# A change to a kernel

A Trainium2 kernel in Tile for eight cores. Each change is traced through the code before it is run; then its result is given, and at the end why.

## The inputs

From the reference program:

~~~python
kernel_name = 'mk_adj_ffn_d2_adj_r2_a02c66'
~~~

The reference program's inputs, by name, type and shape, before any split over the cores:

~~~text
x: bfloat16 [128, 64, 128]
adj: bfloat16 [128, 64, 64]
L0_gnn_W: bfloat16 [128, 128]
L0_gnn_a: bfloat16 [256, 1]
L0_ffn_Wr: bfloat16 [128, 8]
L0_ffn_W1s: bfloat16 [128, 512]
L0_ffn_b1s: bfloat16 [512]
L0_ffn_W2s: bfloat16 [512, 128]
L0_ffn_b2s: bfloat16 [128]
L0_ffn_W1p: bfloat16 [8, 128, 512]
L0_ffn_b1p: bfloat16 [8, 512]
L0_ffn_W2p: bfloat16 [8, 512, 128]
L0_ffn_b2p: bfloat16 [8, 128]
L1_gnn_W_t: bfloat16 [128, 128]
L1_gnn_b_t: bfloat16 [128]
L1_gnn_W_h: bfloat16 [128, 128]
L1_gnn_theta: bfloat16 [128, 128]
L1_ffn_Wg: bfloat16 [128, 8]
L1_ffn_bg: bfloat16 [8]
L1_ffn_W1: bfloat16 [8, 128, 256]
L1_ffn_b1: bfloat16 [8, 256]
L1_ffn_W2: bfloat16 [8, 256, 128]
L1_ffn_b2: bfloat16 [8, 128]
~~~

## The kernel

This version passes the check below. Lines that stand in the diff are not repeated here, as marked.

~~~python
from contextlib import ExitStack
from concourse import mybir
from concourse.masks import make_identity
BF = mybir.dt.bfloat16
F32 = mybir.dt.float32
ACT = mybir.ActivationFunctionType
ALU = mybir.AluOpType
# ... lines 8 to 15 stand in the diff
    return {"x": (ax, None, None), "adj": (ax, None, None)}
class Weaver:
    HOP = 0.16
    def __init__(self):
# ... lines 20 to 30 stand in the diff
            t = max(t, self.free[e]) + d
# ... lines 32 to 48 stand in the diff
            except StopIteration:
                st.remove(s)
                continue
# ... lines 52 to 58 stand in the diff
    return 0.067 + 0.00052 * n
def ac(n, sb=0):
    return 0.144 + 0.000833 * n - (0 if sb else 0.0)
def pe(n):
# ... lines 63 to 80 stand in the diff
        def pmt(shape, dt):
            return pm.tile(shape, dt, name="mm")
        x_v = ins["x"].rearrange("(k b) t d -> (b t) k d", b=2)
        adj_v = ins["adj"].rearrange("(k b) i j -> (b i) k j", b=2)
        adj_b = ins["adj"].rearrange("(k b) i j -> b i k j", b=2)
        x_sb = cst([128, 8, D], BF, "x")
        adj_sb = cst([128, 8, 64], BF, "adj")
        A_bd = cst([128, 8, 128], BF, "Abd")
        W_sb = cst([128, D], BF, "W0")
        a_sb = cst([128, 2], BF, "a0")
        Wr_sb = cst([128, 8], BF, "Wr")
        b1raw = cst([52, 128], BF, "b1raw")
        b2cat = cst([9, D], BF, "b2cat")
        W1 = cst([128, 9, 512], BF, "W1")
        W2 = cst([128, 9, 4, D], BF, "W2")
        G3 = cst([128, 3, D], BF, "G3")
        bt = cst([1, D], BF, "bt")
        Wg_sb = cst([128, 8], BF, "Wg")
        bg = cst([1, 8], BF, "bg")
        b2r = cst([9, D], BF, "b2r")
        V1 = cst([128, 8, 256], BF, "V1")
        V2 = cst([128, 8, 2, D], BF, "V2")
        nc.gpsimd.memset(b2r[:], -1.0)
        nc.gpsimd.memset(A_bd[:], 0.0)
        def ldx(eng, g):
            k0, n = g
            eng.dma_start(x_sb[:, k0:k0 + n, :], x_v[:, k0:k0 + n, :])
        def lda(eng, g):
            k0, n = g
            eng.dma_start(adj_sb[:, k0:k0 + n, :], adj_v[:, k0:k0 + n, :])
        ldx(nc.sync, GA)
        nc.scalar.dma_start(W_sb[:], ins["L0_gnn_W"][:, :])
        lda(nc.sync, GA)
        nc.scalar.dma_start(a_sb[:], ins["L0_gnn_a"].rearrange("(c f) o -> f (c o)", c=2))
        ldx(nc.sync, GB)
        nc.sync.dma_start(adj_sb[:, 2:8, :], adj_v[:, 2:8, :])
        for b in range(2):
            q = slice(b * 64, b * 64 + 64)
            nc.sync.dma_start(A_bd[q, :, q], adj_b[b])
        nc.sync.dma_start(Wr_sb[:], ins["L0_ffn_Wr"][:, :])
        nc.sync.dma_start(b1raw[0:32, :], ins["L0_ffn_b1p"].rearrange("e (c f) -> (e c) f", c=4))
        nc.sync.dma_start(b1raw[32:36, :], ins["L0_ffn_b1s"].rearrange("(c f) -> c f", c=4))
        nc.sync.dma_start(b1raw[36:52, :], ins["L1_ffn_b1"].rearrange("e (c f) -> (e c) f", c=2))
        def lde(e):
            w1 = ins["L0_ffn_W1s"][:, :] if e == 8 else ins["L0_ffn_W1p"][e, :, :]
            w2 = ins["L0_ffn_W2s"] if e == 8 else ins["L0_ffn_W2p"][e, :, :]
            nc.sync.dma_start(W1[:, e, :], w1)
# ... lines 128 to 134 stand in the diff
        nc.sync.dma_start(b2cat[8:9, :], ins["L0_ffn_b2s"].rearrange("(o d) -> o d", o=1))
        for i, nm in enumerate(["theta", "W_t", "W_h"]):
            nc.sync.dma_start(G3[:, i, :], ins["L1_gnn_" + nm][:, :])
        nc.sync.dma_start(bt[:], ins["L1_gnn_b_t"].rearrange("(o d) -> o d", o=1))
        nc.sync.dma_start(Wg_sb[:], ins["L1_ffn_Wg"][:, :])
        nc.sync.dma_start(bg[:], ins["L1_ffn_bg"].rearrange("(o d) -> o d", o=1))
        nc.sync.dma_start(b2r[0:8, :], ins["L1_ffn_b2"][:, :])
        nc.scalar.preload_act_table_set("natural_log_exp_and_others")
        ident = cst([128, 128], BF, "ident")
        make_identity(nc, ident[:])
        eps6 = cst([128, 1], F32, "eps6")
        nc.vector.memset(eps6[:], 1e-6)
        eps5 = cst([128, 1], F32, "eps5")
        nc.vector.memset(eps5[:], 1e-5)
        ones1 = cst([1, 128], BF, "ones1")
        nc.vector.memset(ones1[:], 1.0)
        onec = cst([128, 1], BF, "onec")
        nc.vector.memset(onec[:], 1.0)
        P_bd = cst([128, 8, 128], BF, "Pbd")
        nc.vector.memset(P_bd[:], 0.0)
        mhalf = cst([128, 8], F32, "mhalf")
        nc.gpsimd.memset(mhalf[:], -0.5)
        tie = cst([128, 8], F32, "tie")
        nc.gpsimd.iota(tie[:], pattern=[[1, 8]], base=0, channel_multiplier=0, allow_small_or_imprecise_dtypes=True)
        nc.gpsimd.tensor_scalar(tie[:], tie[:], -TIE, None, op0=ALU.mult)
        mT = [cst([9, 8, 128], BF, f"mT{i}") for i in range(2)]
        W = Weaver()
        b1T = cst([128, 52], F32, "b1T")
        wa = cst([128, 2, 64], BF, "wa")
        nWh = cst([128, D], BF, "nWh")
        bgt = cst([128, 8], F32, "bgt")
        AT = cst([128, 8, 128], BF, "AT")
        ladj = cst([128, 8, 64], F32, "ladj")
        xn = {}
        xT = {}
        for i in "abcd":
            xn[i] = cst([128, 8, D], BF, f"xn{i}")
            xT[i] = cst([128, 8, 128], BF, f"xT{i}")
        stt = cst([128, 4, 8, 6], F32, "stats")
        mvt = cst([128, 4, 8, 2], F32, "mv")
        rst = cst([128, 4, 8], F32, "rstd")
        nb = cst([128, 4, 8], F32, "nb")
        x1 = cst([128, 8, D], F32, "x1")
        x2 = cst([128, 8, D], F32, "x2")
        x2m = cst([128, 8, D], F32, "x2m")
# ... lines 180 to 185 stand in the diff
            WT = cst([128, 128], BF, "WT")
            nc.vector.tensor_copy(WT[:], WT_ps[:])
            wa_ps = pmt([128, 2], F32)
            nc.tensor.matmul(wa_ps[:], lhsT=WT[:], rhs=a_sb[:], start=True, stop=True)
            nc.vector.tensor_copy(wa[:], wa_ps[:].unsqueeze(2).to_broadcast([128, 2, 64]))
        def prep_b1():
# ... lines 192 to 217 stand in the diff
            ends = []
            for k in range(k0, k0 + n):
                w = xeng[(k - k0) % len(xeng)]
                if w == "a":
                    nc.scalar.activation(xn[l][:, k, :], src[:, k, :], ACT.Identity, scale=rst[:, li, k:k + 1], bias=nb[:, li, k:k + 1])
                    ends.append(W.go(("A", 0.39)))
                else:
                    eng = nc.vector if w == "v" else nc.gpsimd
                    eng.tensor_scalar(xn[l][:, k, :], src[:, k, :], mvt[:, li, k, 0:1], rst[:, li, k:k + 1],
# ... lines 227 to 286 stand in the diff
                yield W.go(("A", ac(m)))
                nc.vector.tensor_scalar(e, e, 1.0, None, op0=ALU.add)
                yield W.go(("D", d2(m)))
                nc.vector.reciprocal(e, e)
                yield W.go(("D", 0.07 + 0.00625 * m))
                for b in range(2):
# ... lines 293 to 315 stand in the diff
        nrm = cst([128, 8], F32, "nrm")
        def adjnorm():
            nc.vector.tensor_reduce(nrm[:], adj_sb[:], axis=AX.X, op=ALU.add)
            yield W.go(("D", 0.6))
            nc.scalar.activation(nrm[:], nrm[:], ACT.Ln, bias=eps6[:])
            nc.scalar.activation(nrm[:], nrm[:], ACT.Exp, scale=-0.5)
# ... lines 322 to 344 stand in the diff
        mkb = [cst([128, 8, 8], BF, f"mkb{i}") for i in range(2)]
        cc_t = cst([128, 8], F32, "cc")
        dd_t = cst([128, 8, 8], F32, "dd")
# ... lines 348 to 484 stand in the diff
        ex_t = cst([128, 8, D], F32, "ex")
        pre_t = cst([128, 8, D], F32, "pre")
# ... lines 487 to 537 stand in the diff
            ev = every[:].rearrange("p r k d -> p r (k d)")
            with tc.collective(replica_groups=[list(range(8))], shared_outs=[ev], sems=1) as cc:
                (recv,) = cc.sems
                inc = cc.remote_dma_broadcast_einops(ev, yo[:, k0:k0 + n, :].rearrange("p k d -> p (k d)"), remote_sem=recv, repeat="R p f -> S p R f")
                cc.wait_inc(recv, inc, acquire=[ev])
            for r in range(8):
                nc.sync.dma_start(out_v[:, r, k0:k0 + n, :], every[:, r, :, :])
        def ex(i, g):
# ... lines 546 to 561 stand in the diff
~~~

## The check

Each version is built for the chip and then run in the instruction-level simulator with its race detector on. The run must end, and the outputs must be finite and agree with the reference within bounds. A version can fail by a data race, a semaphore race, a deadlock, NaN or inf, wrong values, a read of memory that it has not written, or a refusal by the build. The simulator fills memory that was never written with NaN and refuses most reads of bytes that still belong to an earlier tile. Tile gives a tile its slot at its first write; tiles of one tag take their slots in the order in which the code first writes them, while other ready work may be reordered; a deadlock over slots is found when the kernel is built. The race detector takes semaphore waits and drains, with what follows from them, as order. Queue order serves between TensorE's matmuls and transposes, except in the row-tile case below; on another engine it does not order a compute instruction's write after an earlier compute instruction's read, whatever the distance. It also counts as data races, when nothing orders them, two engines on one PSUM bank and 32-partition quadrant, reads included; two matmuls from different row tiles of one tiling mode into one bank and quadrant; and two Pool instructions in which different Q7 cores both read or both write the same 16 partitions, the cores being counted from each operand's start partition. A wait on an engine's compute instruction covers its earlier compute instructions. Most reads of SBUF or PSUM bytes last written under another tensor's name are refused, padding included.

## Change 1, to the kernel above

~~~diff
--- before.py
+++ after.py
@@ -8,8 +8,8 @@
 AX = mybir.AxisListType
 ENG = mybir.EngineType
 D = 128
-GA, GB, GC, GD = (0, 2), (2, 2), (4, 2), (6, 2)
-GAB, GCD = (0, 4), (4, 4)
+GA, GB, GC = (0, 2), (2, 3), (5, 3)
+GAB = (0, 5)
 TIE = 2.0 ** -20
 def input_shard_spec():
     ax = ("core_a", "core_b", "hbm")
@@ -20,11 +20,12 @@
         self.flags = {}
         self.free = dict.fromkeys("PADG", 0.0)
         self.t = 0.0
+        self.events = []
     def set(self, name, g, t=None):
         for k in range(g[0], g[0] + g[1]):
             self.flags[name, k] = self.t if t is None else t
-    def have(self, flags):
-        return all(f in self.flags for f in flags)
+    def have(self, flags, t=1e9):
+        return all(f in self.flags and self.flags[f] <= t for f in flags)
     def go(self, *chain, t=None):
         t = self.t if t is None else t
         for e, d in chain:
@@ -32,17 +33,29 @@
             self.free[e] = t
             t += self.HOP
         return t
+    def later(self, t, fn):
+        self.events.append((t, len(self.events), fn))
     def run(self, streams):
         st = [[t, i, g, None] for i, (t, g) in enumerate(streams)]
-        while st:
+        done = 0
+        ev = self.events
+        while st or ev:
             ready = []
             for s in st:
                 if s[3] is None:
                     ready.append((s[0], s[1], s))
                 elif self.have(s[3]):
                     ready.append((max([s[0]] + [self.flags[f] for f in s[3]]), s[1], s))
-            assert ready, [s[3] for s in st]
-            self.t, _, s = min(ready, key=lambda r: r[:2])
+            e = min(ev, key=lambda r: r[:2]) if ev else None
+            assert ready or e, [s[3] for s in st]
+            r = min(ready, key=lambda r: r[:2]) if ready else None
+            if r is None or (e and e[0] <= r[0]):
+                ev.remove(e)
+                self.t = max(self.t, e[0])
+                e[2]()
+                continue
+            self.t = max(self.t, r[0])
+            s = r[2]
             s[3] = None
             try:
                 y = next(s[2])
@@ -52,7 +65,7 @@
             if isinstance(y, list):
                 s[0], s[3] = self.t, y
             else:
-                s[0] = y
+                s[0] = max(y, self.t)
 def d1(n):
     return 0.067 + 0.00104 * n
 def d2(n):
@@ -63,18 +76,21 @@
     return 0.000513 * n
 def ga(n):
     return 0.14 + 0.0021 * n
+def sub(g):
+    return [GA, GB] if g == GAB else [g]
 def fl(name, g):
     return [(name, k) for k in range(g[0], g[0] + g[1])]
 def kernel(tc, ins, outs):
     nc = tc.nc
     out = outs[0]
+    PU = 4
     with ExitStack() as es:
         cp = es.enter_context(tc.sbuf_pool(name="const", bufs=1))
         hp = es.enter_context(tc.sbuf_pool(name="hid", bufs=3))
         tp = es.enter_context(tc.sbuf_pool(name="tmp", bufs=3))
-        pu = es.enter_context(tc.psum_pool(name="pu", bufs=3))
+        pu = es.enter_context(tc.psum_pool(name="pu", bufs=PU))
         pd = es.enter_context(tc.psum_pool(name="pd", bufs=2))
-        pm = es.enter_context(tc.psum_pool(name="pm", bufs=3))
+        pm = es.enter_context(tc.psum_pool(name="pm", bufs=2))
         es.enter_context(tc.manual_schedule(engines={ENG.PE, ENG.Activation, ENG.DVE, ENG.Pool, ENG.SP}))
         def cst(shape, dt, name):
             return cp.tile(shape, dt, name=name)
@@ -128,7 +144,7 @@
             nc.sync.dma_start(W2[:, e, :, :], w2.rearrange("(c f) d -> f c d", c=4))
         lde(0)
         lde(1)
-        ldx(nc.sync, GCD)
+        ldx(nc.sync, GC)
         for e in range(2, 9):
             lde(e)
         nc.sync.dma_start(b2cat[0:8, :], ins["L0_ffn_b2p"][:, :])
@@ -180,6 +196,19 @@
         x3 = cst([128, 8, D], F32, "x3")
         x4 = cst([128, 8, D], F32, "x4")
         yo = cst([128, 8, D], BF, "yo")
+        pm_free = [0.0] * 2
+        def mm(shape, dt, pe_us, emit, read, *chain):
+            while min(pm_free) > W.t:
+                yield min(min(pm_free), W.t + 0.1)
+            i = pm_free.index(min(pm_free))
+            pm_free[i] = 1e9
+            tile = pmt(shape, dt)
+            emit(tile)
+            yield W.go(("P", pe_us)) + 0.05
+            read(tile)
+            t = W.go(*chain)
+            pm_free[i] = t
+            return t
         def prep_wa():
             WT_ps = pmt([128, 128], BF)
             nc.tensor.transpose(WT_ps[:], W_sb[:], ident[:])
@@ -192,26 +221,25 @@
             b1T_ps = pmt([128, 52], BF)
             nc.tensor.transpose(b1T_ps[:], b1raw[:], ident[0:52, 0:52])
             nc.vector.tensor_copy(b1T[:], b1T_ps[:])
-        def layernorm(g, src, l, fast=False, xeng=None):
+        def layernorm(g, src, l, fast=False, xeng="v"):
             k0, n = g
             s = slice(k0, k0 + n)
             li = "abcd".index(l)
-            xeng = xeng or "v"
             for k in range(k0, k0 + n):
                 nc.vector.bn_stats(stt[:, li, k, :], src[:, k, :])
-                yield W.go(("D", 0.2)) - W.HOP
             for k in range(k0, k0 + n):
                 nc.vector.bn_aggr(mvt[:, li, k, :], stt[:, li, k, :])
             rs = rst[:, li, s]
+            yield W.go(("D", 0.28 * n))
             if fast:
-                yield W.go(("D", 0.05 + 0.075 * n))
                 nc.scalar.activation(rs, mvt[:, li, s, 1], ACT.Ln, bias=eps5[:])
                 nc.scalar.activation(rs, rs, ACT.Exp, scale=-0.5)
                 yield W.go(("A", 0.19), ("A", 0.1))
             else:
                 nc.vector.tensor_scalar(rs, mvt[:, li, s, 1], 1e-5, None, op0=ALU.add)
+                yield W.go(("D", 0.08))
                 nc.gpsimd.tensor_tensor(rs, rs, mhalf[:, 0:n], op=ALU.pow)
-                yield W.go(("D", 0.075 * n), ("D", 0.08), ("G", 0.4 + 0.16 * n))
+                yield W.go(("G", 0.4 + 0.16 * n))
             if "a" in xeng:
                 nc.vector.scalar_tensor_tensor(nb[:, li, s], mvt[:, li, s, 0], -1.0, rs, op0=ALU.mult, op1=ALU.mult)
                 yield W.go(("D", 0.08))
@@ -227,60 +255,71 @@
                                       op0=ALU.subtract, op1=ALU.mult)
                     ends.append(W.go(("D", 0.25) if w == "v" else ("G", 0.76)))
             yield max(ends)
-            ps = pmt([128, n, 128], BF)
-            for k in range(n):
-                nc.tensor.transpose(ps[:, k, :], xn[l][:, k0 + k, :], ident[:])
-            nc.vector.tensor_copy(xT[l][:, s, :], ps[:])
-            yield W.go(("P", pe(n * 128)), ("D", d2(n * 128)))
+            def emit(ps):
+                for k in range(n):
+                    nc.tensor.transpose(ps[:, k, :], xn[l][:, k0 + k, :], ident[:])
+            yield (yield from mm([128, n, 128], BF, pe(n * 128), emit, lambda ps: nc.vector.tensor_copy(xT[l][:, s, :], ps[:]), ("D", d2(n * 128))))
+        rl = cst([128, 8, 64], F32, "rl")
         e_t = cst([128, 8, 64], F32, "e")
         mx = cst([128, 8], F32, "mx")
         sm = cst([128, 8], F32, "sm")
         wh = cst([128, 8, D], BF, "wh")
         pt = cst([128, 8, 128], BF, "pt")
+        o_n = cst([128, 8, D], F32, "on")
         def bc(v, n, m):
             return v.unsqueeze(2).to_broadcast([128, n, m])
         def gnn0(g):
             k0, n = g
+            s = slice(k0, k0 + n)
+            m = n * 64
+            N = n * 128
             early = g in (GA, GB)
-            s = slice(k0, k0 + n)
             if g == GA:
                 prep_wa()
             yield from layernorm(g, x_sb, "a", fast=early, xeng="v" if g == GA else "a" if g == GB else "vvp")
             if early:
                 sl = s if g == GA else slice(k0, 8)
                 nc.scalar.activation(ladj[:, sl, :], adj_sb[:, sl, :], ACT.Ln, bias=eps6[:], scale=1.0)
+                W.go(("A", 0.3 if g == GA else 0.5))
+            if g != GA:
+                yield fl("exp", GA)
             xt = xT["a"]
-            z = pmt([128, n, 64], F32)
-            nc.tensor.matmul(z[0:64, :, :], lhsT=wa[:, 1, :], rhs=xt[:, s, 0:64], start=True, stop=False, skip_group_check=True)
-            nc.tensor.matmul(z[64:128, :, :], lhsT=wa[:, 1, :], rhs=xt[:, s, 64:128], start=True, stop=False, skip_group_check=True)
-            for k in range(n):
-                nc.tensor.matmul(z[:, k, :], lhsT=xt[:, k0 + k, :], rhs=wa[:, 0, :], start=False, stop=(k == n - 1), skip_group_check=True)
-            wh_ps = pmt([128, n, D], F32)
-            for k in range(n):
-                nc.tensor.matmul(wh_ps[:, k, :], lhsT=xt[:, k0 + k, :], rhs=W_sb[:], start=True, stop=True)
             e = e_t[:, s, :]
-            m = n * 64
-            nc.vector.tensor_scalar(e, z[:], 0.2, None, op0=ALU.mult)
-            yield W.go(("P", pe(m * 2 + n * 128 + 200)), ("D", d1(m)))
-            nc.vector.tensor_tensor(e, e, z[:], op=ALU.max)
-            yield W.go(("D", d1(m)))
-            nc.vector.tensor_tensor(e, e, ladj[:, s, :], op=ALU.add)
-            yield W.go(("D", d1(m)))
+            def emit_z(z):
+                nc.tensor.matmul(z[0:64, :, :], lhsT=wa[:, 1, :], rhs=xt[:, s, 0:64], start=True, stop=False, skip_group_check=True)
+                nc.tensor.matmul(z[64:128, :, :], lhsT=wa[:, 1, :], rhs=xt[:, s, 64:128], start=True, stop=False, skip_group_check=True)
+                for k in range(n):
+                    nc.tensor.matmul(z[:, k, :], lhsT=xt[:, k0 + k, :], rhs=wa[:, 0, :], start=False, stop=(k == n - 1), skip_group_check=True)
+            def read_z(z):
+                if g == GA:
+                    nc.scalar.activation(rl[:, s, :], z[:], ACT.Relu, scale=0.8)
+                    W.go(("A", ac(m)))
+                    nc.vector.scalar_tensor_tensor(e, z[:], 0.2, ladj[:, s, :], op0=ALU.mult, op1=ALU.add)
+                    nc.vector.tensor_tensor(e, e, rl[:, s, :], op=ALU.add)
+                else:
+                    nc.vector.tensor_scalar(e, z[:], 0.2, None, op0=ALU.mult)
+                    nc.vector.tensor_tensor(e, e, z[:], op=ALU.max)
+            def emit_wh(ps):
+                for k in range(n):
+                    nc.tensor.matmul(ps[:, k, :], lhsT=xt[:, k0 + k, :], rhs=W_sb[:], start=True, stop=True)
+            t = yield from mm([128, n, 64], F32, pe(m * 2 + 200), emit_z, read_z, ("D", d1(m)), ("D", d1(m)))
+            if early:
+                yield from mm([128, n, D], F32, pe(N), emit_wh, lambda ps: nc.scalar.copy(wh[:, s, :], ps[:]), ("A", 0.07 + 0.1 * n))
+            else:
+                yield from mm([128, n, D], F32, pe(N), emit_wh, lambda ps: nc.vector.tensor_copy(wh[:, s, :], ps[:]), ("D", d1(N)))
+            yield t
+            if g != GA:
+                nc.vector.tensor_tensor(e, e, ladj[:, s, :], op=ALU.add)
+                yield W.go(("D", d1(m)))
             nc.vector.tensor_reduce(mx[:, s], e, axis=AX.X, op=ALU.max)
             yield W.go(("D", d1(m)))
             nc.vector.tensor_tensor(e, e, bc(mx[:, s], n, 64), op=ALU.subtract)
-            t = W.go(("D", d1(m)))
-            if early:
-                nc.scalar.copy(wh[:, s, :], wh_ps[:])
-                W.go(("A", 0.07 + n * 0.1))
-            else:
-                nc.vector.tensor_copy(wh[:, s, :], wh_ps[:])
-                W.go(("D", d1(n * 128)))
-            yield t
-            if early:
+            yield W.go(("D", d1(m)))
+            if g == GA:
                 for b in range(2):
                     q = slice(64 * b, 64 * b + 64)
                     nc.scalar.activation(P_bd[q, s, q], e_t[q, s, :], ACT.Exp)
+                W.set("exp", g)
                 yield W.go(("A", 0.2 + 0.1 * n))
             else:
                 nc.scalar.activation(e, e, ACT.Tanh, scale=-0.5)
@@ -293,23 +332,29 @@
                     q = slice(64 * b, 64 * b + 64)
                     nc.gpsimd.tensor_scalar(P_bd[q, s, q], e_t[q, s, :], 2.0, -1.0, op0=ALU.mult, op1=ALU.add)
                 yield W.go(("G", 0.2 + 0.0022 * m))
-            pt_ps = pmt([128, n, 128], BF)
-            for k in range(n):
-                nc.tensor.transpose(pt_ps[:, k, :], P_bd[:, k0 + k, :], ident[:])
-            nc.vector.tensor_copy(pt[:, s, :], pt_ps[:])
-            yield W.go(("P", pe(n * 128)), ("D", d2(n * 128)))
-            s_ps = pmt([128, n], F32)
-            for k in range(n):
-                nc.tensor.matmul(s_ps[:, k:k + 1], lhsT=pt[:, k0 + k, :], rhs=onec[:], start=True, stop=True)
-            o_ps = pmt([128, n, D], F32)
-            for k in range(n):
-                nc.tensor.matmul(o_ps[:, k, :], lhsT=pt[:, k0 + k, :], rhs=wh[:, k0 + k, :], start=True, stop=True)
-            nc.vector.reciprocal(sm[:, s], s_ps[:])
-            for k in range(n):
-                nc.vector.scalar_tensor_tensor(x1[:, k0 + k, :], o_ps[:, k, :], sm[:, k0 + k:k0 + k + 1], x_sb[:, k0 + k, :], op0=ALU.mult, op1=ALU.add)
-            yield W.go(("P", pe(n * 160)), ("D", 0.08 + 0.26 * n))
+            def emit_t(ps):
+                for k in range(n):
+                    nc.tensor.transpose(ps[:, k, :], P_bd[:, k0 + k, :], ident[:])
+            yield (yield from mm([128, n, 128], BF, pe(N), emit_t, lambda ps: nc.vector.tensor_copy(pt[:, s, :], ps[:]), ("D", d2(N))))
+            def emit_s(ps):
+                for k in range(n):
+                    nc.tensor.matmul(ps[:, k:k + 1], lhsT=pt[:, k0 + k, :], rhs=onec[:], start=True, stop=True)
+            def emit_o(ps):
+                for k in range(n):
+                    nc.tensor.matmul(ps[:, k, :], lhsT=pt[:, k0 + k, :], rhs=wh[:, k0 + k, :], start=True, stop=True)
+            def read_o(ps):
+                if g == GA:
+                    for k in range(n):
+                        nc.vector.scalar_tensor_tensor(x1[:, k0 + k, :], ps[:, k, :], sm[:, k0 + k:k0 + k + 1], x_sb[:, k0 + k, :], op0=ALU.mult, op1=ALU.add)
+                else:
+                    nc.vector.tensor_tensor(o_n[:, s, :], ps[:], bc(sm[:, s], n, D), op=ALU.mult)
+            yield from mm([128, n], F32, 0.03 * n, emit_s, lambda ps: nc.vector.reciprocal(sm[:, s], ps[:]), ("D", 0.08))
+            yield (yield from mm([128, n, D], F32, pe(N), emit_o, read_o, ("D", 0.26 * n if g == GA else d1(N))))
             if g == GA:
                 prep_b1()
+            else:
+                nc.gpsimd.tensor_tensor(x1[:, s, :], o_n[:, s, :], x_sb[:, s, :], op=ALU.add)
+                yield W.go(("G", ga(N)))
             yield from layernorm(g, x1, "b", fast=g == GA)
             W.set("l0", g)
             yield from router(g, 0, xT["b"], Wr_sb, tie)
@@ -322,23 +367,24 @@
             yield W.go(("A", 0.2), ("A", 0.1))
             nc.gpsimd.tensor_tensor(A_bd[:], A_bd[:], bc(nrm[:], 8, 128), op=ALU.mult)
             for i in range(2):
-                nc.gpsimd.memset(mT[i][:], 1.0)
+                nc.gpsimd.memset(mT[i][:], 1.0 + i)
             W.go(("G", 3.6))
             yield fl("l0", GB)
             nc.sync.dma_start(V1[:], ins["L1_ffn_W1"].rearrange("e d f -> d e f"))
             nc.sync.dma_start(V2[:], ins["L1_ffn_W2"].rearrange("e (c f) d -> f e c d", c=2))
-            yield fl("l0", GCD)
+            yield fl("l0", GC)
             nc.gpsimd.tensor_scalar(nWh[:], G3[:, 2, :], -1.0, None, op0=ALU.mult)
-            yield W.go(("G", 0.5)) + 1.0
+            yield W.go(("G", 0.5))
             for h in range(2):
-                ps = pmt([128, 4, 128], BF)
-                for k in range(4):
-                    nc.tensor.transpose(ps[:, k, :], A_bd[:, h * 4 + k, :], ident[:])
-                nc.vector.tensor_tensor(AT[:, h * 4:h * 4 + 4, :], ps[:], bc(nrm[:, h * 4:h * 4 + 4], 4, 128), op=ALU.mult)
-                yield W.go(("P", pe(512)), ("D", 0.6)) + 1.0
-            bg_ps = pmt([128, 8], F32)
-            nc.tensor.matmul(bg_ps[:], lhsT=ones1[:], rhs=bg[:], start=True, stop=True)
-            nc.vector.tensor_tensor(bgt[:], bg_ps[:], tie[:], op=ALU.add)
+                ks = range(h * 4, h * 4 + 4)
+                hs = slice(h * 4, h * 4 + 4)
+                def emit(ps):
+                    for k in ks:
+                        nc.tensor.transpose(ps[:, k - h * 4, :], A_bd[:, k, :], ident[:])
+                yield from mm([128, 4, 128], BF, pe(512), emit, lambda ps: nc.vector.tensor_tensor(AT[:, hs, :], ps[:], bc(nrm[:, hs], 4, 128), op=ALU.mult), ("D", 0.6))
+                yield W.t + 1.0
+            yield from mm([128, 8], F32, 0.06, lambda ps: nc.tensor.matmul(ps[:], lhsT=ones1[:], rhs=bg[:], start=True, stop=True),
+                          lambda ps: nc.vector.tensor_tensor(bgt[:], ps[:], tie[:], op=ALU.add), ("D", 0.08))
         lg = [cst([128, 8, 8], F32, f"lg{i}") for i in range(2)]
         m8 = [cst([128, 8, 8], F32, f"m8{i}") for i in range(2)]
         mk = [cst([128, 8, 8], F32, f"mk{i}") for i in range(2)]
@@ -348,137 +394,159 @@
         def router(g, i, xt, Wsb, bias):
             k0, n = g
             s = slice(k0, k0 + n)
-            ps = pmt([128, n, 8], F32)
-            for k in range(n):
-                nc.tensor.matmul(ps[:, k, :], lhsT=xt[:, k0 + k, :], rhs=Wsb[:], start=True, stop=True)
             l = lg[i][:, s, :]
-            nc.vector.tensor_tensor(l, ps[:], bias[:].unsqueeze(1).to_broadcast([128, n, 8]), op=ALU.add)
-            yield W.go(("P", 0.03 * n), ("D", 0.09))
+            def emit(ps):
+                for k in range(n):
+                    nc.tensor.matmul(ps[:, k, :], lhsT=xt[:, k0 + k, :], rhs=Wsb[:], start=True, stop=True)
+            yield (yield from mm([128, n, 8], F32, 0.03 * n, emit,
+                                 lambda ps: nc.vector.tensor_tensor(l, ps[:], bias[:].unsqueeze(1).to_broadcast([128, n, 8]), op=ALU.add), ("D", 0.09)))
             for k in range(k0, k0 + n):
                 nc.vector.max(m8[i][:, k, :], lg[i][:, k, :])
+            yield W.go(("D", 0.077 * n))
             m = mk[i][:, s, :]
             m2 = m8[i][:, s, 1:2].to_broadcast([128, n, 8])
             nc.vector.tensor_tensor(m, l, m2, op=ALU.is_ge)
+            t = W.go(("D", 0.09))
             if i:
                 nc.vector.tensor_tensor(mkb[i][:, s, :], l, m2, op=ALU.is_ge)
-            t = W.go(("D", 0.077 * n), ("D", 0.18))
-            if i == 0:
+                tb = W.go(("D", 0.09))
+            else:
                 nc.vector.tensor_tensor(cc_t[:, s], m8[i][:, s, 0], m8[i][:, s, 1], op=ALU.add)
+                yield W.go(("D", 0.08))
                 d = dd_t[:, s, :]
                 nc.vector.scalar_tensor_tensor(d, bc(cc_t[:, s], n, 8), -0.5, l, op0=ALU.mult, op1=ALU.add)
-                yield W.go(("D", 0.09), ("D", 0.1), t=t)
+                yield W.go(("D", 0.09))
                 nc.scalar.activation(d, d, ACT.Tanh)
                 yield W.go(("A", 0.12))
                 nc.vector.tensor_scalar(d, d, 0.5, 0.5, op0=ALU.mult, op1=ALU.add)
+                yield W.go(("D", 0.08))
                 nc.vector.tensor_tensor(mkb[i][:, s, :], m, d, op=ALU.mult)
+                tb = W.go(("D", 0.09))
                 nc.vector.tensor_tensor(m, m, d, op=ALU.mult)
-                t = W.go(("D", 0.1), ("D", 0.2))
+                t = W.go(("D", 0.09))
             W.set(f"mk{i}", g, t)
+            yield tb
+            def emit_t(ps):
+                for k in range(n):
+                    nc.tensor.transpose(ps[:, k, :], mkb[i][:, k0 + k, :], ident[:])
+            t = yield from mm([8, n, 128], BF, pe(n * 128), emit_t, lambda ps: nc.vector.tensor_copy(mT[i][0:8, s, :], ps[:]), ("D", d2(n * 128)))
+            W.set(f"mT{i}", g, t)
             yield t
-            t_ps = pmt([8, n, 128], BF)
-            for k in range(n):
-                nc.tensor.transpose(t_ps[:, k, :], mkb[i][:, k0 + k, :], ident[:])
-            nc.vector.tensor_copy(mT[i][0:8, s, :], t_ps[:])
-            yield W.go(("P", pe(n * 128)), ("D", d2(n * 128)))
-            W.set(f"mT{i}", g)
-        hts = {0: cst([128, 3, 4, 512], BF, "h0"), 1: cst([128, 3, 2, 512], BF, "h1")}
-        done1 = {}
-        def combine(layer, g, e, dn, t):
+        NH = 4
+        hts = {0: cst([128, NH, 4, 384], BF, "h0"), 1: cst([128, NH, 2, 384], BF, "h1")}
+        def stt1(layer, kk, dn, k, e, dst):
+            nc.vector.scalar_tensor_tensor(dst[:, kk, :], dn[:, k, :], mk[layer][:, kk, e:e + 1], x4[:, kk, :], op0=ALU.mult, op1=ALU.add)
+        def combine(layer, g, e, dn):
             k0, n = g
             s = slice(k0, k0 + n)
             N = n * 128
             if layer == 0 and e == 8:
                 nc.vector.tensor_tensor(x2[:, s, :], dn[:], x2[:, s, :], op=ALU.add)
-                t = W.go(("D", d1(N)), t=t)
+                t = W.go(("D", d1(N)))
                 W.set("x2", g, t)
                 return t
             if layer == 1 and e == 7:
                 for k in range(n):
-                    kk = k0 + k
-                    nc.vector.scalar_tensor_tensor(yo[:, kk, :], dn[:, k, :], mk[1][:, kk, e:e + 1], x4[:, kk, :], op0=ALU.mult, op1=ALU.add)
-                t = W.go(("D", 0.263 * n), t=t)
+                    stt1(1, k0 + k, dn, k, e, yo)
+                t = W.go(("D", 0.263 * n))
                 W.set("yo", g, t)
                 return t
-            acc = x4 if layer else x2
-            tmp = tp.tile([128, n, D], F32, name="tmp")
-            nc.vector.tensor_tensor(tmp[:], dn[:], bc(mk[layer][:, s, e], n, D), op=ALU.mult)
-            t = W.go(("D", d1(N)), t=t)
+            v = 1 if layer == 1 and e else 0
+            for k in range(v):
+                stt1(1, k0 + k, dn, k, e, x4)
+                W.go(("D", 0.263))
+            s = slice(k0 + v, k0 + n)
+            N = (n - v) * 128
+            tmp = tp.tile([128, n - v, D], F32, name=f"tmp{n - v}")
+            nc.vector.tensor_tensor(tmp[:], dn[:, v:n, :], bc(mk[layer][:, s, e], n - v, D), op=ALU.mult)
+            t = W.go(("D", d1(N)))
+            def add():
+                if layer == 1 and e == 0:
+                    src = x4 if W.have(fl("x4", g)) else x3
+                    W.set("c1", g)
+                else:
+                    src = x1 if layer == 0 and e == 0 else x4 if layer else x2
+                acc = x4 if layer else x2
+                nc.gpsimd.tensor_tensor(acc[:, s, :], src[:, s, :], tmp[:], op=ALU.add)
+                W.set("tmp", (ntmp[1], 1), W.go(("G", ga(N))))
+                ntmp[1] += 1
             if layer == 1 and e == 0:
-                for k in range(n):
-                    kk = k0 + k
-                    src = x4 if W.have([("x4", kk)]) else x3
-                    nc.gpsimd.tensor_tensor(x4[:, kk, :], src[:, kk, :], tmp[:, k, :], op=ALU.add)
-                    W.go(("G", ga(128)), t=t)
-                W.set("c1", g)
-                return t
-            src = x1 if layer == 0 and e == 0 else acc
-            nc.gpsimd.tensor_tensor(acc[:, s, :], src[:, s, :], tmp[:], op=ALU.add)
-            W.go(("G", ga(N)), t=t)
+                add()
+            else:
+                W.later(t, add)
             return t
-        dn_free = [0.0, 0.0]
-        def downs(layer, g, e, h, hi, t):
+        ntmp = [0, 0]
+        ndn = [0]
+        def downs(layer, g, e, h, hi):
             nch = 2 if layer else 4
             w2 = V2[:, e, :, :] if layer else W2[:, e, :, :]
             k0, n = g
+            need = fl(f"mT{layer}" if layer == 0 and e == 8 else f"mk{layer}", g)
+            j = ndn[0]
+            ndn[0] += 1
+            while not W.have(need + ([("dn", j - 2)] if j > 1 else []), W.t + 0.05):
+                yield False
             dn = pd.tile([128, n, D], F32, name="dn")
-            t = max(t, dn_free.pop(0))
             ex = layer == 0 and e == 8
             for k in range(n):
                 ts = slice(k * 128, (k + 1) * 128)
                 for c in range(nch):
                     nc.tensor.matmul(dn[:, k, :], lhsT=h[:, hi, c, ts], rhs=w2[:, c, :], start=(c == 0), stop=(c == nch - 1 and not ex))
-                    t1 = W.go(("P", pe(128)), t=t)
+                    t = W.go(("P", pe(128)))
                     if c == nch - 1 and ex:
                         nc.tensor.matmul(dn[:, k, :], lhsT=mT[0][:, k0 + k, :], rhs=b2cat[:], start=False, stop=True)
-                        t1 = W.go(("P", pe(128)))
+                        t = W.go(("P", pe(128)))
                     if k == n - 1 and c == nch - 1:
-                        dn_free.append(combine(layer, g, e, dn, t1))
-                    yield
+                        W.later(t, lambda: W.set("dn", (j, 1), combine(layer, g, e, dn)))
+                    yield True
         def main(steps):
             fifo = []
-            due = []
             cnt = [0, 0]
-            gend = [0.0] * 3
+            nup = 0
             def pop(q):
-                while q > 0 and fifo:
-                    if next(fifo[0], fifo) is fifo:
+                got = 0
+                while got < q and fifo:
+                    i, gen = fifo[0]
+                    if not W.have([("g", i)], W.t + 0.05):
+                        break
+                    r = next(gen, None)
+                    if r is None:
                         fifo.pop(0)
+                    elif r:
+                        got += 1
                     else:
-                        q -= 1
+                        break
+                return got
+            def fill():
+                yield W.free["P"] if pop(2) else W.t + 0.1
             for layer, g, e in steps:
-                waits = fl("l1" if layer else "l0", g)
-                if layer == 0 and e == 8:
-                    waits += fl("mT0", g)
-                if not W.have(waits):
-                    fifo += due
-                    due = []
-                    pop(1000)
-                yield waits
+                while not W.have(fl("l1" if layer else "l0", g), W.t) or len(fifo) >= NH - 1:
+                    yield from fill()
                 nch = 2 if layer else 4
                 w1 = V1[:, e, :] if layer else W1[:, e, :]
                 b0 = 36 + 2 * e if layer else 4 * e
                 k0, n = g
                 T = n * 128
                 h = hts[layer]
-                hi = cnt[layer] % 3
+                hi = cnt[layer] % NH
                 cnt[layer] += 1
                 xf = xT["d" if layer else "b"][:, k0:k0 + n, :].rearrange("p k t -> p (k t)")
                 for c in range(nch):
+                    while nup >= PU and not W.have([("g", nup - PU)], W.t + 0.05):
+                        yield from fill()
                     up = pu.tile([128, 512], F32, name="up")
                     nc.tensor.matmul(up[:, 0:T], lhsT=w1[:, c * 128:(c + 1) * 128], rhs=xf, start=True, stop=True)
-                    nc.scalar.activation(h[:, hi, c, 0:T], up[:, 0:T], ACT.Gelu, bias=b1T[:, b0 + c:b0 + c + 1], scale=1.0)
-                    t = W.go(("P", pe(T)), t=max(W.t, gend[-3]))
-                    gend.append(W.go(("A", ac(T)), t=t))
-                    if c == 0:
-                        fifo += due
-                        due = []
-                    pop(n)
-                    yield max(W.free["P"], gend[-2] - W.HOP)
-                if not W.have(fl(f"mk{layer}", g)):
-                    yield fl(f"mk{layer}", g)
-                due.append(downs(layer, g, e, h, hi, gend[-1]))
-            fifo += due
-            pop(1000)
+                    def gelu(up=up, nup=nup, c=c):
+                        nc.scalar.activation(h[:, hi, c, 0:T], up[:, 0:T], ACT.Gelu, bias=b1T[:, b0 + c:b0 + c + 1], scale=1.0)
+                        W.set("g", (nup, 1), W.go(("A", ac(T))))
+                    W.later(W.go(("P", pe(T))), gelu)
+                    nup += 1
+                    yield W.free["P"]
+                    if pop(n):
+                        yield W.free["P"]
+                fifo.append((nup - 1, downs(layer, g, e, h, hi)))
+            while fifo:
+                yield from fill()
         f_t = cst([128, 8, D], BF, "f")
         th_t = cst([128, 8, D], F32, "th")
         o_t = cst([128, 8, D], F32, "o")
@@ -487,51 +555,57 @@
         def gnn1(g):
             k0, n = g
             s = slice(k0, k0 + n)
+            N = n * 128
+            xt = xT["c"]
+            th, o, ex, pre = (v[:, s, :] for v in (th_t, o_t, ex_t, pre_t))
+            def proj(rhs, lhs=None, bias=False):
+                def emit(ps):
+                    for k in range(n):
+                        nc.tensor.matmul(ps[:, k, :], lhsT=(xt if lhs is None else lhs)[:, k0 + k, :], rhs=rhs, start=True, stop=not bias)
+                        if bias:
+                            nc.tensor.matmul(ps[:, k, :], lhsT=ones1[:], rhs=bt[:], start=False, stop=True)
+                return emit
+            def emit_d(ps):
+                for k in range(n):
+                    nc.tensor.matmul(ps[:, k, :], lhsT=AT[:, k0 + k, :], rhs=f_t[:, k0 + k, :], start=True, stop=False)
+                    nc.tensor.matmul(ps[:, k, :], lhsT=xt[:, k0 + k, :], rhs=nWh[:], start=False, stop=True)
             yield fl("x2", g)
             yield from layernorm(g, x2, "c")
-            xt = xT["c"]
-            f_ps = pmt([128, n, D], F32)
-            for k in range(n):
-                nc.tensor.matmul(f_ps[:, k, :], lhsT=xt[:, k0 + k, :], rhs=G3[:, 0, :], start=True, stop=True)
-            nc.vector.tensor_copy(f_t[:, s, :], f_ps[:])
-            t = W.go(("P", pe(n * 128)), ("D", d1(n * 128)))
-            yield W.free["P"]
-            t_ps = pmt([128, n, D], F32)
-            for k in range(n):
-                nc.tensor.matmul(t_ps[:, k, :], lhsT=xt[:, k0 + k, :], rhs=G3[:, 1, :], start=True, stop=False)
-                nc.tensor.matmul(t_ps[:, k, :], lhsT=ones1[:], rhs=bt[:], start=False, stop=True)
-            nc.scalar.activation(th_t[:, s, :], t_ps[:], ACT.Tanh, scale=0.5)
-            yield max(t, W.go(("P", pe(n * 256)), ("A", 0.06 + n * 0.104)))
-            d_ps = pmt([128, n, D], F32)
-            for k in range(n):
-                nc.tensor.matmul(d_ps[:, k, :], lhsT=AT[:, k0 + k, :], rhs=f_t[:, k0 + k, :], start=True, stop=False)
-                nc.tensor.matmul(d_ps[:, k, :], lhsT=xt[:, k0 + k, :], rhs=nWh[:], start=False, stop=True)
-            th = th_t[:, s, :]
-            nc.vector.scalar_tensor_tensor(th, th, 1.0, d_ps[:], op0=ALU.add, op1=ALU.mult)
-            yield W.go(("P", pe(n * 256)), ("D", d1(n * 128)))
-            h_ps = pmt([128, n, D], F32)
-            for k in range(n):
-                nc.tensor.matmul(h_ps[:, k, :], lhsT=xt[:, k0 + k, :], rhs=G3[:, 2, :], start=True, stop=True)
-            o = o_t[:, s, :]
-            ex = ex_t[:, s, :]
-            nc.vector.scalar_tensor_tensor(o, th, 0.5, h_ps[:], op0=ALU.mult, op1=ALU.add)
-            yield W.go(("P", pe(n * 128)), ("D", d1(n * 128)))
-            nc.scalar.activation(ex, o, ACT.Exp)
-            nc.vector.scalar_tensor_tensor(pre_t[:, s, :], o, 0.0, x2[:, s, :], op0=ALU.max, op1=ALU.add)
-            W.go(("D", d1(n * 128)))
-            yield W.go(("A", 1.3 + ac(n * 128)), ("A", 1.3))  - 1.3
-            nc.vector.scalar_tensor_tensor(x3[:, s, :], ex, 1.0, pre_t[:, s, :], op0=ALU.min, op1=ALU.add)
-            yield W.go(("D", d1(n * 128)))
+            tf = yield from mm([128, n, D], F32, pe(N), proj(G3[:, 0, :]), lambda ps: nc.vector.tensor_copy(f_t[:, s, :], ps[:]), ("D", d1(N)))
+            tt = yield from mm([128, n, D], F32, pe(2 * N), proj(G3[:, 1, :], bias=True),
+                               lambda ps: nc.scalar.activation(th, ps[:], ACT.Tanh, scale=0.5), ("A", 0.06 + n * 0.104))
+            yield tf
+            yield tt - 0.3
+            yield (yield from mm([128, n, D], F32, pe(2 * N), emit_d,
+                                 lambda ps: nc.vector.scalar_tensor_tensor(th, th, 1.0, ps[:], op0=ALU.add, op1=ALU.mult), ("D", d1(N)))) - 0.3
+            yield (yield from mm([128, n, D], F32, pe(N), proj(G3[:, 2, :]),
+                                 lambda ps: nc.vector.scalar_tensor_tensor(o, th, 0.5, ps[:], op0=ALU.mult, op1=ALU.add), ("D", d1(N))))
+            nc.vector.tensor_scalar(ex, o, 0.0, -0.5, op0=ALU.min, op1=ALU.mult)
+            yield W.go(("D", d2(N)))
+            nc.scalar.activation(ex, ex, ACT.Tanh)
+            nc.vector.tensor_scalar(pre, o, 0.0, None, op0=ALU.max)
+            t = W.go(("A", 0.1 + n * 0.107))
+            yield min(t, W.go(("D", d2(N))))
+            nc.gpsimd.tensor_tensor(pre, pre, x2[:, s, :], op=ALU.add)
+            W.go(("G", ga(N)))
+            yield t
+            nc.vector.tensor_scalar(ex, ex, 1.0, None, op0=ALU.add)
+            yield W.go(("D", d2(N)))
+            nc.vector.reciprocal(ex, ex)
+            yield W.go(("D", 0.07 + n * 0.8))
+            nc.vector.scalar_tensor_tensor(x3[:, s, :], ex, 2.0, pre, op0=ALU.mult, op1=ALU.add)
+            yield W.go(("D", d1(N)))
             yield from layernorm(g, x3, "d")
             W.set("l1", g)
             yield from router(g, 1, xT["d"], Wg_sb, bgt)
-            y_ps = pmt([128, n, D], F32)
-            for k in range(n):
-                nc.tensor.matmul(y_ps[:, k, :], lhsT=mT[1][:, k0 + k, :], rhs=b2r[:], start=True, stop=True)
-            src = x4 if W.have(fl("c1", g)) else x3
-            nc.vector.tensor_tensor(x4[:, s, :], y_ps[:], src[:, s, :], op=ALU.add)
-            W.go(("P", pe(n * 128)), ("D", d1(n * 128)))
-            W.set("x4", g)
+            def read_y(ps):
+                src = x4 if W.have(fl("c1", g)) else x3
+                nc.vector.tensor_tensor(x4[:, s, :], ps[:], src[:, s, :], op=ALU.add)
+                W.set("x4", g)
+            def emit_y(ps):
+                for k in range(n):
+                    nc.tensor.matmul(ps[:, k, :], lhsT=mT[1][:, k0 + k, :], rhs=b2r[:], start=True, stop=True)
+            yield from mm([128, n, D], F32, pe(N), emit_y, read_y, ("D", d1(N)))
         out_v = out.rearrange("(r k b) t d -> (b t) r k d", r=8, b=2)
         def exchange(i, k0, n):
             every = cst([128, 8, n, D], BF, f"every{i}")
@@ -546,16 +620,10 @@
             yield fl("yo", g)
             exchange(i, *g)
         def mainstream():
-            steps = [(0, GA, e) for e in range(4)]
-            steps += [(0, GB, e) for e in range(4)]
-            steps += [(0, GAB, e) for e in range(4, 9)]
-            steps += [(0, GCD, e) for e in range(4)]
-            steps += [(0, GC, e) for e in range(4, 9)]
-            steps += [(0, GD, e) for e in range(4, 9)]
-            steps += [(1, GAB, e) for e in range(8)]
-            steps += [(1, GCD, e) for e in range(8)]
+            steps = [(0, g, e) for g in (GA, GB, GC) for e in range(9)]
+            steps += [(1, g, e) for g in (GA, GB, GC) for e in range(8)]
             yield from main(steps)
         W.run([
-            (3.7, gnn0(GA)), (3.6, mainstream()), (5.3, gnn0(GB)), (9.0, adjnorm()), (10.5, gnn0(GCD)),
-            (0.0, gnn1(GAB)), (0.0, gnn1(GC)), (0.0, gnn1(GD)), (0.0, ex(0, GAB)), (0.0, ex(1, GCD)),
+            (3.7, gnn0(GA)), (3.6, mainstream()), (5.3, gnn0(GB)), (9.0, adjnorm()), (18.0, gnn0(GC)),
+            (0.0, gnn1(GA)), (0.0, gnn1(GB)), (0.0, gnn1(GC)), (0.0, ex(0, GA)), (0.0, ex(1, GB)), (0.0, ex(2, GC)),
         ])
~~~

### Trace

1. The hunks, in order.
   - Groups become GA=(0,2), GB=(2,3), GC=(5,3).
   - `Weaver` gains `events` and `later`, a timed `have`, and a `run` that mixes events with streams.
   - PSUM pools become pu 4, pd 2, pm 2; `ldx` now loads GC.
   - `mm` is a new generator around `pmt` tiles. `layernorm`, `gnn0`, `adjnorm`, `router` and `gnn1` move onto it.
   - `gnn0` gains `rl` and `o_n`. `mT[1]` is filled with 2.0.
   - `hts` gets NH=4 slots of 384 columns. `combine` splits off `stt1` and delays the Pool add.
   - `downs` waits on flags. `main` delays Gelu through a closure.
   - `gnn1` computes ELU through Tanh. Steps, exchanges and stream starts are regrouped.

2. PSUM space: one bank is 2 KiB per partition. `up` [128,512] F32 is 2048 B. `dn` and the mm tiles with n=3 are 3*128*4 = 1536 B. The AT transpose, 4*128*2 = 1024 B, fits too. The pools take 4+2+2 = 8 banks, which is all of them. It fits.

3. Groups: GA covers k 0–1, GB 2–4, GC 5–7. `x_sb` is loaded in the same three pieces. `ladj` is written for 0:2 by GA and for `slice(k0, 8)` = 2:8 by GB, so GC's read at 5:8 has a writer. Exchanges use 2, 3 and 3. Coverage is complete.

4. pm slots: can a third tile be wanted while two are unread? `mm` sets `pm_free[i] = 1e9` until its read is emitted, so its own users hold at most two. `prep_wa` and `prep_b1` call `pmt` directly. `prep_wa` runs first of all. `prep_b1` runs after GA's last `mm` has been read. Only GB can hold a tile then, because `adjnorm` reaches `mm` only after the l0 flags of GB and GC. One slot remains, which closes this.

5. ELU: with o below zero, tanh(-o/2)+1 = 2/(1+e^o). Its reciprocal times 2 is 1+e^o, so x3 carries +2 over x2+ELU. `mT[1]` row 8 is 2.0 and `b2r` row 8 is -1, giving -2 in the y product. The layernorm of x3 ignores a constant shift. The arithmetic agrees.

6. GA's new z path: Relu with scale 0.8 plus 0.2z equals leaky ReLU, and `rl[:, s, :]` is written by ScalarE before VectorE reads it. GB and GC use max(0.2z, z) and add `ladj` afterwards. All operands are legal: each instruction has at most one PSUM tensor input, and Pool touches only SBUF (`o_n`, `x_sb`).

7. Gelu closure: which names are frozen? The line is `def gelu(up=up, nup=nup, c=c):`, with body `nc.scalar.activation(h[:, hi, c, 0:T], ..., bias=b1T[:, b0 + c:b0 + c + 1], ...)`. `up`, `nup` and `c` are bound at definition. `h`, `hi`, `b0` and `T` remain variables of `main` and are looked up when the event fires. Does the event fire before `main` rebinds them?

8. Event time: `W.later(W.go(("P", pe(T))), gelu)`. In `go`, `self.free[e] = t` comes before `t += self.HOP`, and `return t` follows. The event therefore lies at free["P"] + 0.16. `main` then does `yield W.free["P"]`, which is 0.16 earlier. `run` takes an event before a stream only if `e[0] <= r[0]`, so `main` resumes first.

9. Step 0, (0, GA, 0): T=256, pe = 0.131, hi=0, b0=0. Suppose chunk 0 ends at τ. Its Gelu event is at τ+0.16. `main` resumes at τ, `pop` finds an empty fifo and returns 0, and chunk 1 is issued, ending at τ+0.131. `main` resumes there and issues chunk 2, ending at τ+0.262. Event 0 fires at τ+0.16 with hi still 0, which is right. Chunks 1 and 2 behave alike: event 1 at τ+0.291, event 2 at τ+0.422. Chunk 3 ends at τ+0.393, with its event at τ+0.553. Other PE work can shift these figures, but not the 0.16 gap.

10. After chunk 3, `main` resumes at the end of that matmul. `if pop(n):` is false because the fifo is empty. The loop over c ends, `fifo.append` runs and step 1 starts in the same resume. The l0 flags of GA are already there and len(fifo)=1 is under 3, so no `fill` yields. Then `b0` = 4 and `hi = cnt[layer] % NH` = 1 are assigned. Only afterwards comes the wait `nup >= PU`. Event 3 is still pending, and event 2 (0.029 later) is pending too.

11. When those events fire they look up hi=1 and b0=4. Chunks 2 and 3 of step 0 are thus written to `h[:, 1, 2]` and `h[:, 1, 3]` with expert 1's bias. Flags ("g",2) and ("g",3) are still set, so `downs` for step 0 is released. Its argument `hi` was passed as 0, and it reads `h[:, hi, c, ts]` for c = 0..3, including `h[:, 0, 3]`.

12. Could something else have written `h[:, 0, 3]` by then? `h0` is a const tile with no memset in the printed lines. Slot 0 is rebound only at step 4. Before step 3 starts, `len(fifo) >= NH - 1` (three entries) makes `main` drain downs 0 first. At that matmul, slot 0 chunk 3 has no writer. Dependencies follow the bytes actually accessed, so no ordering supplies the data.

13. Remaining places, briefly. `up` reuse is held by the g flags, and `dn` reuse by the j-2 flags. In `combine`, the e=7 `yo` write could be emitted before expert 6's delayed add if VectorE is backlogged; that is possible but depends on timing. It comes far later than step 12.

14. Weighing: the unfrozen `hi` and `b0` matter in the very first step on every schedule, since the 0.16 hop always puts the event behind the resume. The first visible effect should be the first down projection's TensorE read of hidden columns that were never written. The simulator holds NaN there, so a NaN report is the nearest alternative; wrong biases alone would come after it.

Verdict before the run: it reads memory that it has not written, or goes out of bounds (chance of passing: 4 in 100).

### Result

The version read memory that it had not written, or went out of bounds.

~~~text
concourse.bass_interp.WorkerFailure: Worker process crashed during simulation: 1 (exit code 1), 2 (exit code 1), 3 (exit code 1), 4 (exit code 1), 5 (exit code 1), 6 (exit code 1), 7 (exit code 1), 8 (exit code 1)
Worker 1 raised RuntimeError: Attempt to read data for sbuf tensor h0_238 (id: 74) accessed memory that's uninitialized
(The other workers' errors are in this exception's `raised`, and on stderr.)
~~~

## Trying a fix

Steps 10 to 12 found it: `h0_238` is the `h0` tile, whose column `h[:, 0, 3]` the delayed Gelu leaves unwritten through unfrozen `hi`; `b0`, `h` and `T` slip alike. Two more printed places can emit a reader first: `gnn1` before `adjnorm` writes `AT`, `nWh`, `bgt`, and step 13's `combine` before the previous add.

~~~diff
--- before.py
+++ after.py
@@ -386,4 +386,5 @@
             yield from mm([128, 8], F32, 0.06, lambda ps: nc.tensor.matmul(ps[:], lhsT=ones1[:], rhs=bg[:], start=True, stop=True),
                           lambda ps: nc.vector.tensor_tensor(bgt[:], ps[:], tie[:], op=ALU.add), ("D", 0.08))
+            W.set("adj", (0, 1))
         lg = [cst([128, 8, 8], F32, f"lg{i}") for i in range(2)]
         m8 = [cst([128, 8, 8], F32, f"m8{i}") for i in range(2)]
@@ -458,4 +459,5 @@
             s = slice(k0 + v, k0 + n)
             N = (n - v) * 128
+            ntmp[0] += 1
             tmp = tp.tile([128, n - v, D], F32, name=f"tmp{n - v}")
             nc.vector.tensor_tensor(tmp[:], dn[:, v:n, :], bc(mk[layer][:, s, e], n - v, D), op=ALU.mult)
@@ -498,5 +500,10 @@
                         t = W.go(("P", pe(128)))
                     if k == n - 1 and c == nch - 1:
-                        W.later(t, lambda: W.set("dn", (j, 1), combine(layer, g, e, dn)))
+                        def fin():
+                            if ntmp[0] != ntmp[1]:
+                                W.later(W.t + 0.05, fin)
+                            else:
+                                W.set("dn", (j, 1), combine(layer, g, e, dn))
+                        W.later(t, fin)
                     yield True
         def main(steps):
@@ -537,5 +544,5 @@
                     up = pu.tile([128, 512], F32, name="up")
                     nc.tensor.matmul(up[:, 0:T], lhsT=w1[:, c * 128:(c + 1) * 128], rhs=xf, start=True, stop=True)
-                    def gelu(up=up, nup=nup, c=c):
+                    def gelu(up=up, nup=nup, c=c, h=h, hi=hi, b0=b0, T=T):
                         nc.scalar.activation(h[:, hi, c, 0:T], up[:, 0:T], ACT.Gelu, bias=b1T[:, b0 + c:b0 + c + 1], scale=1.0)
                         W.set("g", (nup, 1), W.go(("A", ac(T))))
@@ -570,5 +577,5 @@
                     nc.tensor.matmul(ps[:, k, :], lhsT=AT[:, k0 + k, :], rhs=f_t[:, k0 + k, :], start=True, stop=False)
                     nc.tensor.matmul(ps[:, k, :], lhsT=xt[:, k0 + k, :], rhs=nWh[:], start=False, stop=True)
-            yield fl("x2", g)
+            yield fl("x2", g) + [("adj", 0)]
             yield from layernorm(g, x2, "c")
             tf = yield from mm([128, n, D], F32, pe(N), proj(G3[:, 0, :]), lambda ps: nc.vector.tensor_copy(f_t[:, s, :], ps[:]), ("D", d1(N)))
~~~

Each Gelu now keeps its own slot, bias column and width, so all four chunks of slot 0 are written before the first down projection. The `adj` flag depends only on `gnn0` of GB and GC, so no cycle arises. A postponed `combine` waits for an add that is already in the event list, so it ends. No space is added. The risk left is a further ordering or precision fault that the early stop hid. Chance of passing: 77 in 100.

The patched version passed the check.

The run confirms that the patched version passes; it was not run on a chip. Binding `h`, `hi`, `b0` and `T` cures the fault. The `adj` and `fin` guards are unproven alone and add more order than needed: `adj` precedes `layernorm`, and `fin` also delays middle experts. "depends only on `gnn0` of GB and GC" is false: both await `fl("exp", GA)`. Expert 7's `yo` still awaits no `x4` flag.

## Why change 1 failed

The deciding rule is Python's: a closure's free variables are looked up when it runs, not when it is defined. Before the change `main` emitted each Gelu in line, directly after its `up` matmul, so `hi`, `b0` and `T` could not be rebound in between. A chip would be harmed too: the code sends activations to the wrong slot with the wrong bias, so the down projection multiplies whatever SBUF held.

The trace in hindsight. The forecast was right, by the true cause. Steps 7, 8, 10 and 11 decided it and hold, and the times 0.131, 0.291, 0.422, 0.553 and the 0.029 gap recount correctly. In step 9, "Chunks 1 and 2 behave alike" is false for chunk 2: its event at τ+0.422 comes after `main` has rebound `hi` at τ+0.393, as steps 10 and 11 say. In step 4, `prep_b1` does not follow GA's last `mm`: `layernorm` and `router` use `mm` after it. GA holds no tile at that point, though. Step 12 argues only from chunk 3; on step 9's figures chunk 2 of slot 0 also lacks a writer and is read earlier in the loop.

The first run settles the doubt in step 14 between a NaN report and an uninitialized read. It did not reach the second hazard, in step 13, of `yo` emitted before expert 6's delayed add. The patched version rules that out: `ntmp[0]` counts the adds planned, `ntmp[1]` those emitted, and `fin` postpones `combine` while they differ, for expert 8 of layer 0 as well. Neither run shows whether that order, or `gnn1` ahead of `adjnorm`, would have gone wrong.

To carry over. When emission of an instruction moves into a delayed closure, check every free name in its body (slot, bias column, length) against the loop's next rebinding, comparing the event's time with the time at which the loop resumes.
